# A change to a kernel

A Trainium2 kernel in raw Bass. Each change is traced through the code before it is run; then its result is given, and at the end why.

## The inputs

The reference program's inputs, by name, type and shape:

~~~text
x: float32 [16, 112, 256]
ctx_1024: float32 [16, 375, 256]
mask_Bx1xSxS2_ff1: float32 [16, 1, 112, 375]
g_xattn: float32 [2]
g_ffn: float32 [2]
L0_xattn_Wq: float32 [256, 1024]
L0_xattn_Wk: float32 [256, 1024]
L0_xattn_Wv: float32 [256, 1024]
L0_xattn_Wo: float32 [1024, 256]
L0_xattn_bo: float32 [256]
L0_ffn_w_gate: float32 [768, 256]
L0_ffn_w_up: float32 [768, 256]
L0_ffn_w_down: float32 [256, 768]
L1_xattn_wq_w: float32 [256, 256]
L1_xattn_wq_b: float32 [256]
L1_xattn_wk_w: float32 [256, 256]
L1_xattn_wk_b: float32 [256]
L1_xattn_wv_w: float32 [256, 256]
L1_xattn_wv_b: float32 [256]
L1_xattn_wo_w: float32 [256, 256]
L1_xattn_wo_b: float32 [256]
L1_ffn_norm_weight: float32 [256]
L1_ffn_router_w: float32 [8, 256]
L1_ffn_sw1: float32 [256, 1024]
L1_ffn_sb1: float32 [1024]
L1_ffn_sw2: float32 [1024, 256]
L1_ffn_sb2: float32 [256]
L1_ffn_ew1: float32 [8, 256, 1024]
L1_ffn_eb1: float32 [8, 1024]
L1_ffn_ew2: float32 [8, 1024, 256]
L1_ffn_eb2: float32 [8, 256]
~~~

## The kernel

This version passes the check below. Parts that the changes do not touch are left out, as marked.

~~~python
import concourse.bass as bass
from concourse import mybir
from contextlib import ExitStack
F32 = mybir.dt.float32
F16 = mybir.dt.float16
U32 = mybir.dt.uint32
I32 = mybir.dt.int32
I16, U16 = mybir.dt.int16, mybir.dt.uint16
ALU = mybir.AluOpType
ACT = mybir.ActivationFunctionType
AX = mybir.AxisListType
B, S, D, NC = 16, 112, 256, 375
# ... lines 13 to 23 left out
E = 8
# ... lines 25 to 59 left out
def clear_semaphores(nc):
    used = sorted(nc.released_uncleared_semaphores)
# ... lines 62 to 83 left out
def norm_phase(nc, tag, x_res, ident32, xh, xl, n_out=None, rms_w=None, quant=None, weights=((), 0), start=None,
               quantiser=None):
    with ExitStack() as ctx:
# ... lines 87 to 191 left out
        def _(act):
            def split(i):
                src, hi, lo = loads[i]
                st = stage[:, i % SB, 0:hi.free_size()]
                act.wait_ge(arrived[i % SB], 16 * (i // SB + 1))
                nc.scalar.activation(st, st, ACT.Copy, scale=WS).then_inc(scaled, 1)
                act.wait_ge(scaled, i + 1)
                nc.scalar.activation(hi, st, ACT.Copy).then_inc(w_hi, 1)
            for i in range(min(2, len(loads))):
                split(i)
# ... lines 202 to 207 left out
            for i in range(2, len(loads)):
                split(i)
# ... lines 210 to 242 left out
def attention0_phase(nc, A, x_res, xh, xl, ident32, tanh_g, ctx16, start):
    SC = float(DH0) ** -0.5 / (WS * WS)
    PW = 384
    with ExitStack() as ctx:
# ... lines 247 to 301 left out
        assert len(NUMBER) == len(SEQUENCE) == B * 19
# ... lines 303 to 804 left out
def attention1_phase(nc, A, x_res, xh, xl, ident32, ident16, tanh_g, ctx16, out, kept):
# ... lines 806 to 811 left out
    with ExitStack() as ctx:
# ... lines 813 to 865 left out
        assert len(SEQUENCE) == B * 7
# ... lines 867 to 1112 left out
                nc.vector.tensor_tensor(on[:].rearrange("p (h d) -> p h d", h=H), o[:, :, 0:DH1],
                                        rinv[:].unsqueeze(2).to_broadcast([S, H, DH1]), ALU.mult).then_inc(o_ready, 1)
            dve.wait_ge(bias_ready, 1)
            dve.wait_ge(own_made, 6)
            for par in range(2):
                nc.vector.tensor_scalar(bias_q[:, par, :], bias[:, 0, :], own[:, par:par + 1], None, ALU.mult
                                        ).then_inc(bias_ready, 1)
            nc.vector.tensor_scalar(bo_g[:], bo[:], tanh_g[0:S, 1:2], None, ALU.mult).then_inc(bo_scaled, 1)
            link(nc.vector.tensor_scalar(gate[:], tanh_g[0:S, 1:2], 1.0 / (WS * WS), None, ALU.mult))
            dve.wait_ge(zeroed, CONSTS)
            for name, b in FIRST:
                low(name, b)
            for g in range(SLOTS):
                if g < G:
                    maxima(g)
                for name, b in slot_job(g):
                    low(name, b)
                if 0 <= g - 2 < G and (g - 2) % NP == NP - 1:
                    normalise((g - 2) // NP)
def moe_front_phase(nc, A, x_all, xh, xl, ident32, tanh_g, w1, w2, tile_expert, tile_b1, pick, share, target, xt32,
                    xt_in, rows, out, kept, y, stored):
    LAG, RING = 3, 4
    NW = 4 * (E + 1)
    SHARED = E - 1
    with ExitStack() as ctx:
        sb, ps, sem = make_allocators(nc, ctx)
        norm = x_all[0:S]
        where = norm[:].rearrange("p t d -> p (t d)").bitcast(F16)
        at_row = where[:, 0:2 * B * 128].rearrange("p (n r) -> p n r", r=128)
        at_tile = where[:, 2 * B * 128:2 * B * (128 + 3 * MAXT)].rearrange("p (n a m) -> p n a m", a=3, m=MAXT)
        stage = sb("m_stage", [128, LB, CH])
        stats, mv = sb("m_stats", [S, B, 6]), sb("m_mv", [S, B, 2])
        small = sb("m_small", [S, 8, B])
        nw, nws = sb("m_nw", [128, KD]), sb("m_nws", [128, KD])
        rw32, rw = sb("m_rw32", [128, KD, E]), sb("m_rw", [128, KD, 2, E], F16)
        b2 = sb("m_b2", [E + 1, 2, D], F16)
        wT = sb("m_wT", [E + 1, 2, B, S], F16)
        lg, prob = sb("m_lg", [S, B, E]), sb("m_prob", [S, B, E])
        top, idx = sb("m_top", [S, B, 8]), sb("m_idx", [S, B, 8], U32)
        idxf = sb("m_idxf", [S, B, 2])
        num_e, num_t = sb("m_num_e", [128, E]), sb("m_num_t", [128, MAXT])
        den, rden = sb("m_den", [S, B]), sb("m_rden", [S, B])
        hot = sb("m_hot", [S, 2, B, E])
        both = sb("m_both", [S, B, E], F16)
        part = sb("m_part", [S, 2, B])
        part16 = sb("m_part16", [S, 2, 2, B], F16)
        pos_tile, pos_row = sb("m_pos_tile", [S, 2, B]), sb("m_pos_row", [S, 2, B], F16)
        token, lane = sb("m_token", [S, 2, B], F16), sb("m_lane", [S, 128], F16)
        found_token, unfilled = sb("m_found_token", [128, MAXT]), sb("m_unfilled", [128, MAXT])
        tile_hot = sb("m_tile_hot", [128, MAXT, E])
        wts, tmp = sb("m_wts", [S, B, E]), sb("m_tmp", [S, B, E])
        before, ones = sb("m_before", [S, 128], F16), sb("m_ones", [S, 128], F16)
        sums = sb("m_sums", [128, 2, B, E])
        count = sb("m_count", [128, B, E])
        tiles, ends, base = sb("m_tiles", [128, E]), sb("m_ends", [128, 2, E]), sb("m_base", [128, E])
        slot, pos = sb("m_slot", [S, B, E]), sb("m_pos", [S, 2, B])
        tile_ex = sb("m_tile_ex", [128, MAXT])
        digit, packed = sb("m_digit", [1, MAXT]), sb("m_packed", [1, NPACK])
        b1 = sb("m_b1", [128, E + 1, HC1])
        bsel = sb("m_bsel", [128, MAXT, E])[:]
        reach = bsel[:, :, 0:E - 1]
        gate = sb("m_gate", [S, 1])
        h32 = sb("m_h32", [128, 2, GW])
        hh, hl = sb("m_hh", [128, RING, GW], F16), sb("m_hl", [128, RING, GW], F16)
        b2_32 = y[0][0:E + 1, 0, :]
        p1 = ps("m_p1", [128, 2, 512])
        p2 = ps("m_p2", [128, TG, 512])
        px = ps("m_px", [128, 2, 512])
        names = ("consts", "small_in", "stat_chain", "var_ready", "std_ready", "scale_ready", "normed", "normed_act",
                 "nw_ready", "rw_hi", "rw_ready", "x_transposed", "x_hi", "x_lo", "logits", "summed", "exp_done",
                 "chain", "both_ready", "ranked", "wts_ready", "wt_moved", "wt_hi", "wt_lo", "b2_hi", "b2_ready",
                 "parts_ready", "rows_placed", "tiles_placed", "located", "index_ready", "rows_out",
                 "numbered", "w_hi", "w_lo", "up_done", "relu_done", "h_hi", "h_lo",
                 "down_done", "bias_chain", "added", "gate_made")
        (consts, small_in, stat_chain, var_ready, std_ready, scale_ready, normed, normed_act, nw_ready, rw_hi,
         rw_ready, x_transposed, x_hi, x_lo, logits, summed, exp_done, chain, both_ready, ranked, wts_ready,
         wt_moved, wt_hi, wt_lo, b2_hi, b2_ready, parts_ready, rows_placed, tiles_placed, located, index_ready,
         rows_out, numbered, w_hi, w_lo, up_done, relu_done,
         h_hi, h_lo, down_done, bias_chain, added, gate_made) = (sem(f"m_{n}") for n in names)
        arrived = [sem(f"m_w_in{i}") for i in range(LB)]
# ... lines 1193 to 1200 stand in the diff
            return (E if c < 4 else c // 4 - 1), c % 4
        def place(part, c):
            e, q = source(c)
            e = SHARED if e == E else e
            if q < KD:
                return w1[part][q][:, e, :]
            return w2[:, e, 4 * (q - KD):4 * (q - KD) + 4, part, :]
        def staged(c):
            e, q = source(c)
            st = stage[:, c % LB, :]
            return st if q < KD else st.rearrange("p (j n) -> p j n", n=D)
        def scale_of(c):
            e, q = source(c)
            return nws[:, q:q + 1] if q < KD else WS
        @block.sync
        def _(sp):
            sp.dma_start(nw[:], A["norm_wT"]).then_inc(small_in, 16)
            sp.dma_start(rw32[:], A["router_wT"]).then_inc(small_in, 16)
            sp.dma_start(b2_32, A["b2"]).then_inc(small_in, 16)
            sp.dma_start(b1[:], A["b1T"]).then_inc(small_in, 16)
            def store_rows(g):
                if g < NG // 2:
                    sp.wait_ge(normed, TG * (g + 1))
                else:
                    sp.wait_ge(normed_act, TG * (g + 1 - NG // 2))
                sp.dma_start(rows.rearrange("(t p) d -> p t d", p=S)[:, g * TG:(g + 1) * TG], norm[:, g * TG:(g + 1) * TG]
                             ).then_inc(rows_out, 16)
            for c in range(NW):
                if c in (3, 4):
                    store_rows(2 * (c - 3))
                    store_rows(2 * (c - 3) + 1)
                wait(sp, w_lo, c - LB + 1)
                e, q = source(c)
                sp.dma_start(stage[:, c % LB, :], A["w"][e][:, q * CH:(q + 1) * CH]).then_inc(arrived[c % LB], 16)
        @block.gpsimd
        def _(pool):
            nc.gpsimd.memset(before[:], 1.0).then_inc(numbered, 1)
            pool.wait_ge(numbered, 1)
            nc.gpsimd.affine_select(out=before[:], in_=before[:], compare_op=ALU.is_gt, fill=0.0, base=0,
                                    pattern=[[1, 128]], channel_multiplier=-1).then_inc(consts, 1)
            nc.gpsimd.memset(ones[:], 1.0).then_inc(consts, 1)
            nc.gpsimd.iota(num_e[:], pattern=[[1, E]], base=0, channel_multiplier=0,
                           allow_small_or_imprecise_dtypes=True).then_inc(consts, 1)
            nc.gpsimd.iota(num_t[:], pattern=[[1, MAXT]], base=0, channel_multiplier=0,
                           allow_small_or_imprecise_dtypes=True).then_inc(consts, 1)
            nc.gpsimd.memset(wT[:, 1], 0.0).then_inc(consts, 1)
            nc.gpsimd.memset(wT[:, 0], 1.0).then_inc(consts, 1)
            nc.gpsimd.iota(token[:], pattern=[[0, 2], [S, B]], base=1, channel_multiplier=1,
                           allow_small_or_imprecise_dtypes=True).then_inc(consts, 1)
            nc.gpsimd.iota(lane[:], pattern=[[1, 128]], base=0, channel_multiplier=0,
                           allow_small_or_imprecise_dtypes=True).then_inc(consts, 1)
            pool.wait_ge(rows_out, 16 * NG)
            def add_shared(g):
                pool.wait_ge(added, TG * (g + 1))
                nc.gpsimd.dma_start(out[g * TG:(g + 1) * TG].rearrange("t p d -> p t d"), y[g % 2], accum_op=ALU.add
                                    ).then_inc(stored[g % 2], 16)
            add_shared(0)
            pool.wait_ge(index_ready, 1)
            pool.wait_ge(located, 1)
            for i in range(XR):
                nc.gpsimd.indirect_dma_start(xt32[:, i, :], None, rows,
                                             bass.IndirectOffsetOnAxis(pick[:, i:i + 1], 0)).then_inc(xt_in[i], 16)
            for g in range(1, NG):
                add_shared(g)
            for i in range(XR):
                pool.wait_ge(xt_in[i], 16)
        @block.tensor
        def _(pe):
            def transpose(g):
                if g < 2:
                    pe.wait_ge(normed, TG * (g + 1))
                else:
                    pe.wait_ge(normed_act, TG * (g - 1))
                for k in range(KD):
                    j = g * KD + k
                    wait(pe, x_lo, j - 3)
                    for i in range(TG):
                        mm = nc.tensor.transpose(p2[:, j % 4, i * S:(i + 1) * S],
                                                 norm[:, g * TG + i, k * 128:(k + 1) * 128], ident32[0:S, 0:S])
                    mm.then_inc(x_transposed, 1)
# ... lines 1281 to 1340 left out
                        mm = nc.tensor.matmul(p2[0:S, i, 0:D], a[:, r, ii], w2[:, SHARED, j, b, :],
                                              start=(j == 0 and part == 0), stop=False)
                    if j == HC1 - 1:
                        for part, (a, b) in enumerate(((0, 0), (0, 1), (1, 0))):
                            mm = nc.tensor.matmul(p2[0:S, i, 0:D], wT[:, a, g * TG + i, :], b2[:, b], start=False,
                                                  stop=(part == 2))
                mm.then_inc(down_done, 1)
            for g in range(NG):
                transpose(g)
                if g < NG - 1:
                    up(g)
            route()
            for n in range(LAG, STEPS + LAG):
                if n < STEPS:
                    up(n)
                second(n - LAG)
                if n == RANK_AT:
                    rank()
                if n == MOVE_AT:
                    move_weights()
                if n == FIND_AT:
                    find()
        @block.scalar
        def _(act):
            def split(c):
                act.wait_ge(arrived[c % LB], 16 * (c // LB + 1))
                if c >= NW - 4 + KD:
                    act.wait_ge(down_done, STEPS)
                elif c >= NW - 4:
                    act.wait_ge(up_done, STEPS)
                nc.scalar.activation(place(0, c), staged(c), ACT.Copy, scale=scale_of(c)).then_inc(w_hi, 1)
            def high_x(g):
                for k in range(KD):
                    j = g * KD + k
                    act.wait_ge(x_transposed, j + 1)
                    nc.scalar.activation(xh[:, k, g * GW:(g + 1) * GW], p2[:, j % 4, 0:GW], ACT.Copy).then_inc(x_hi, 1)
            def hidden(n):
                j = n % HC1
                act.wait_ge(up_done, n + 1)
                wait(act, h_lo, n - 1)
                nc.scalar.activation(h32[:, n % 2, :], p1[:, n % 2, 0:GW], ACT.Relu, bias=b1[:, E, j:j + 1],
                                     scale=1.0 / WS).then_inc(relu_done, 1)
                act.wait_ge(relu_done, n + 1)
                wait(act, down_done, n - RING + 1)
                nc.scalar.activation(hh[:, n % RING, :], h32[:, n % 2, :], ACT.Copy).then_inc(h_hi, 1)
            act.wait_ge(small_in, NSMALL)
            nc.scalar.activation(nws[:], nw[:], ACT.Copy, scale=WS).then_inc(nw_ready, 1)
            act.wait_ge(nw_ready, 1)
            for k in range(KD):
                nc.scalar.activation(rw[:, k, 0, :], rw32[:, k, :], ACT.Copy, scale=nws[:, k:k + 1]).then_inc(rw_hi, 1)
            split(0)
            act.wait_ge(var_ready, 1)
            nc.scalar.activation(small[:, 1, :], small[:, 0, :], ACT.Sqrt).then_inc(std_ready, 1)
            split(1)
            act.wait_ge(var_ready, 2)
            nc.scalar.activation(small[:, 4, :], small[:, 3, :], ACT.Sqrt).then_inc(std_ready, 1)
            nc.scalar.activation(b2[:, 0], b2_32, ACT.Copy, scale=WS).then_inc(b2_hi, 1)
            act.wait_ge(scale_ready, 1)
            act.wait_ge(kept, 16 * B)
            for t in range(HALF, B):
                nc.scalar.activation(norm[:, t, 0:D], norm[:, t, 0:D], ACT.Identity, bias=small[:, 7, t:t + 1],
                                     scale=small[:, 6, t:t + 1]).then_inc(normed_act, 1)
                if t % 4 == 3:
                    high_x(t // 4 - 2)
            high_x(2)
            hidden(0)
            high_x(3)
            hidden(1)
            split(2)
            act.wait_ge(summed, 1)
            nc.scalar.activation(prob[:], lg[:], ACT.Exp, scale=-1.0 / WS).then_inc(exp_done, 1)
            hidden(2)
            split(3)
            for n in range(3, STEPS):
                hidden(n)
                for c in CHUNKS.get(n, ()):
                    split(c)
                if n == MOVE_AT:
                    act.wait_ge(consts, 8)
                    for g in range(NG):
# ... lines 1421 to 1427 stand in the diff
            def split(c):
                dve.wait_ge(w_hi, c + 1)
                nc.vector.scalar_tensor_tensor(out=place(1, c), in0=staged(c), scalar=scale_of(c), in1=place(0, c),
                                               op0=ALU.mult, op1=ALU.subtract).then_inc(w_lo, 1)
            def low_x(g):
                for k in range(KD):
                    j = g * KD + k
                    dve.wait_ge(x_hi, j + 1)
                    nc.vector.tensor_tensor(xl[:, k, g * GW:(g + 1) * GW], p2[:, j % 4, 0:GW],
                                            xh[:, k, g * GW:(g + 1) * GW], ALU.subtract).then_inc(x_lo, 1)
            def low(n):
                dve.wait_ge(h_hi, n + 1)
                nc.vector.tensor_tensor(hl[:, n % RING, :], h32[:, n % 2, :], hh[:, n % RING, :], ALU.subtract
                                        ).then_inc(h_lo, 1)
            def add(g):
                dve.wait_ge(down_done, g * HC1 + HC1)
                wait(dve, stored[g % 2], 16 * (g // 2))
                for i in range(TG):
                    nc.vector.tensor_scalar(y[g % 2][:, i, :], p2[0:S, i, 0:D], gate[:], None, ALU.mult).then_inc(added, 1)
            def move_low():
                for g in range(NG):
                    dve.wait_ge(wt_hi, g + 1)
                    nc.vector.tensor_tensor(wT[0:E, 1, g * TG:(g + 1) * TG, :].rearrange("p t s -> p (t s)"),
                                            px[0:E, g % 2, 0:GW],
                                            wT[0:E, 0, g * TG:(g + 1) * TG, :].rearrange("p t s -> p (t s)"),
                                            ALU.subtract).then_inc(wt_lo, 1)
            stat = Chain(dve, stat_chain)
            link = Chain(dve, chain)
            bias = Chain(dve, bias_chain)
            var, std, rstd, var2, std2, r2, scale, shift = (small[:, i, :] for i in range(8))
            def reciprocal_root(v, root, out_, n):
                dve.wait_ge(std_ready, n)
                stat(nc.vector.reciprocal(out_, root))
                stat(nc.vector.tensor_tensor(tmp[:, :, 0], out_, out_, ALU.mult))
                stat(nc.vector.tensor_tensor(tmp[:, :, 0], tmp[:, :, 0], v, ALU.mult))
                stat(nc.vector.tensor_scalar(tmp[:, :, 0], tmp[:, :, 0], -0.5, 1.5, ALU.mult, ALU.add))
                stat(nc.vector.tensor_tensor(out_, out_, tmp[:, :, 0], ALU.mult))
            for i in range(PACK):
                last = nc.vector.memset(digit[:, i:MAXT:PACK], float(8 ** i))
            for t in range(B):
                last = nc.vector.bn_stats(stats[:, t, :], norm[:, t, 0:D])
            stat(last)
            for t in range(B):
                last = nc.vector.bn_aggr(mv[:, t, :], stats[:, t, :])
            stat(last)
            nc.vector.tensor_scalar(var, mv[:, :, 1], 1e-5, None, ALU.add).then_inc(var_ready, 1)
            dve.wait_ge(nw_ready, 1)
            dve.wait_ge(rw_hi, KD)
            for k in range(KD):
                last = nc.vector.scalar_tensor_tensor(out=rw[:, k, 1, :], in0=rw32[:, k, :], scalar=nws[:, k:k + 1],
                                                      in1=rw[:, k, 0, :], op0=ALU.mult, op1=ALU.subtract)
            last.then_inc(rw_ready, 1)
            reciprocal_root(var, std, rstd, 1)
            stat(nc.vector.tensor_tensor(tmp[:, :, 1], rstd, rstd, ALU.mult))
            stat(nc.vector.tensor_tensor(tmp[:, :, 1], tmp[:, :, 1], mv[:, :, 1], ALU.mult))
            nc.vector.tensor_scalar(var2, tmp[:, :, 1], 1e-8, None, ALU.add).then_inc(var_ready, 1)
            dve.wait_ge(b2_hi, 1)
            nc.vector.scalar_tensor_tensor(out=b2[:, 1], in0=b2_32, scalar=WS, in1=b2[:, 0], op0=ALU.mult,
                                           op1=ALU.subtract).then_inc(b2_ready, 1)
            dve.wait_ge(var_ready, 2)
            reciprocal_root(var2, std2, r2, 2)
            stat(nc.vector.tensor_tensor(scale, rstd, r2, ALU.mult))
            nc.vector.scalar_tensor_tensor(out=shift, in0=mv[:, :, 0], scalar=-1.0, in1=scale, op0=ALU.mult,
                                           op1=ALU.mult).then_inc(scale_ready, 1)
            dve.wait_ge(kept, 16 * B)
            for t in range(HALF):
                nc.vector.tensor_scalar(norm[:, t, 0:D], norm[:, t, 0:D], mv[:, t, 0:1], small[:, 6, t:t + 1],
                                        ALU.subtract, ALU.mult).then_inc(normed, 1)
            split(0)
            low_x(0)
            split(1)
            low_x(1)
            low_x(2)
            nc.vector.tensor_scalar(gate[:], tanh_g[0:S, 3:4], 1.0 / WS, None, ALU.mult).then_inc(gate_made, 1)
            low_x(3)
            split(2)
            low(0)
            dve.wait_ge(logits, 1)
            pr = px[0:S, 0, 0:2 * B * E].rearrange("p (t a e) -> p t a e", t=B, a=2)
            link(nc.vector.tensor_copy(tmp[:], pr[:, :, 1, :]))
            nc.vector.tensor_tensor(lg[:], tmp[:], pr[:, :, 0, :], ALU.add).then_inc(summed, 1)
            low(1)
            dve.wait_ge(exp_done, 1)
            link(nc.vector.tensor_scalar(lg[:], prob[:], 1.0, None, ALU.add))
            link(nc.vector.reciprocal(prob[:], lg[:]))
            low(2)
            split(3)
            for t in range(B):
                last = nc.vector.max(top[:, t, :], prob[:, t, :])
            link(last)
            for t in range(B):
                last = nc.vector.max_index(idx[:, t, :], top[:, t, :], prob[:, t, :])
            link(last)
            low(3)
            link(nc.vector.tensor_copy(idxf[:], idx[:, :, 0:2]))
            dve.wait_ge(consts, 8)
            for i in range(2):
                nc.vector.tensor_tensor(hot[:, i], num_e[0:S].unsqueeze(1).to_broadcast([S, B, E]),
                                        idxf[:, :, i:i + 1].to_broadcast([S, B, E]), ALU.is_equal)
            link(nc.vector.tensor_tensor(den[:], top[:, :, 0], top[:, :, 1], ALU.add))
            nc.vector.tensor_tensor(both[:], hot[:, 0], hot[:, 1], ALU.add).then_inc(both_ready, 1)
# ... lines 1529 to 1535 stand in the diff
            link(nc.vector.tensor_tensor(tmp[:], hot[:, 1], part[:, 1].unsqueeze(2).to_broadcast([S, B, E]),
                                         ALU.mult))
            nc.vector.tensor_tensor(wts[:], wts[:], tmp[:], ALU.add).then_inc(wts_ready, 1)
            link(nc.vector.tensor_copy(part16[:, 0], part[:]))
            link(nc.vector.tensor_tensor(part16[:, 1], part[:], part16[:, 0], ALU.subtract))
            low(5)
            dve.wait_ge(ranked, 1)
            link(nc.vector.tensor_copy(count[:], px[:, 1, B * E:2 * B * E].rearrange("p (t e) -> p t e", t=B)))
            nc.vector.tensor_copy(slot[:], px[0:S, 1, 0:B * E].rearrange("p (t e) -> p t e", t=B))
            src, turn = count[:], 0
            for step in (1, 2, 4, 8):
                dst = sums[:, turn]
                nc.vector.tensor_copy(dst[:, 0:step], src[:, 0:step])
                link(nc.vector.tensor_tensor(dst[:, step:], src[:, step:], src[:, 0:B - step], ALU.add))
# ... lines 1550 to 1556 stand in the diff
            run, turn = tiles[:], 0
            for step in (1, 2, 4):
                dst = ends[:, turn]
                nc.vector.tensor_copy(dst[:, 0:step], run[:, 0:step])
                link(nc.vector.tensor_tensor(dst[:, step:], run[:, step:], run[:, 0:E - step], ALU.add))
                run, turn = dst, 1 - turn
            low(7)
            nc.vector.tensor_tensor(tmp[:], src[0:S], count[0:S], ALU.subtract)
            link(nc.vector.tensor_tensor(base[:], run, tiles[:], ALU.subtract))
            link(nc.vector.tensor_tensor(slot[:], slot[:], tmp[:], ALU.add))
# ... lines 1567 to 1573 stand in the diff
                link(nc.vector.tensor_reduce(pos[:, i], tmp[:], AX.X, ALU.add))
            link(nc.vector.tensor_scalar(pos_tile[:], pos[:], -63.5, 1.0 / 128.0, ALU.add, ALU.mult))
            link(nc.vector.tensor_scalar(pos_tile[:], pos_tile[:], MAGIC, None, ALU.add))
            link(nc.vector.tensor_scalar(pos_tile[:], pos_tile[:], -MAGIC, None, ALU.add))
            nc.vector.scalar_tensor_tensor(out=pos_row[:], in0=pos_tile[:], scalar=-128.0, in1=pos[:], op0=ALU.mult,
                                           op1=ALU.add).then_inc(parts_ready, 1)
            low(9)
            dve.wait_ge(rows_out, 16 * NG)
            dve.wait_ge(x_transposed, NG * KD)
            dve.wait_ge(parts_ready, 1)
            link(nc.vector.tensor_tensor(at_tile[:, :, 0], num_t[0:S].unsqueeze(1).to_broadcast([S, 2 * B, MAXT]),
                                         pos_tile[:].rearrange("p i t -> p (i t)").unsqueeze(2).to_broadcast(
                                             [S, 2 * B, MAXT]), ALU.is_equal))
            def place_tile(a, value):
                nc.vector.tensor_tensor(at_tile[:, :, a], at_tile[:, :, 0], value.rearrange("p i t -> p (i t)").unsqueeze(
                    2).to_broadcast([S, 2 * B, MAXT]), ALU.mult).then_inc(tiles_placed, 1)
            def place_row(i):
                nc.vector.tensor_tensor(at_row[:, i * B:(i + 1) * B, :], lane[:].unsqueeze(1).to_broadcast([S, B, 128]),
                                        pos_row[:, i, :].unsqueeze(2).to_broadcast([S, B, 128]), ALU.is_equal
                                        ).then_inc(rows_placed, 1)
            dve.wait_ge(gate_made, 1)
            for n in range(10, STEPS + LAG + 1):
                if n < STEPS:
                    low(n)
                for c in CHUNKS.get(n, ()):
                    split(c)
                if n % HC1 == LAG and n > LAG:
                    add(n // HC1 - 1)
                if n == 10:
                    place_tile(1, part16[:, 0])
                    place_tile(2, part16[:, 1])
                if n == 11:
                    place_tile(0, token[:])
                if n in (12, 13):
                    place_row(n - 12)
                if n == FIND_AT + 2:
                    bias(nc.vector.tensor_tensor(reach, num_t[:].unsqueeze(2).to_broadcast([128, MAXT, E - 1]),
                                                 run[:, 0:E - 1].unsqueeze(1).to_broadcast([128, MAXT, E - 1]),
                                                 ALU.is_ge))
                    bias(nc.vector.tensor_reduce(tile_ex[:], reach, AX.X, ALU.add))
                    bias(nc.vector.tensor_tensor(tile_hot[:], num_e[:].unsqueeze(1).to_broadcast([128, MAXT, E]),
                                                 tile_ex[:].unsqueeze(2).to_broadcast([128, MAXT, E]), ALU.is_equal))
                if n == FIND_AT + 1:
                    dve.wait_ge(located, 1)
                    bias(nc.vector.tensor_copy(found_token[:], px[:, 1, 0:MAXT]))
                    bias(nc.vector.tensor_copy(share[:], px[:, 1, MAXT:2 * MAXT]))
                    nc.vector.tensor_scalar(pick[:], found_token[:], -1.0, 0.0, ALU.add, ALU.max).then_inc(index_ready, 1)
                    bias(nc.vector.tensor_tensor(share[:], share[:], px[:, 1, 2 * MAXT:3 * MAXT], ALU.add))
                    nc.vector.tensor_scalar(share[:], share[:], tanh_g[:, 3:4], 1.0 / WS, ALU.mult, ALU.mult)
                    bias(nc.vector.tensor_scalar(unfilled[:], found_token[:], 0.0, float(T + 1), ALU.is_equal, ALU.mult))
                    nc.vector.scalar_tensor_tensor(out=target[:], in0=found_token[:], scalar=-1.0, in1=unfilled[:],
                                                   op0=ALU.add, op1=ALU.add)
                if n == FIND_AT + 3:
                    bias(nc.vector.tensor_tensor(digit[:], digit[:], tile_ex[0:1, :], ALU.mult))
                    bias(nc.vector.tensor_reduce(packed[:], digit[:].rearrange("p (a b) -> p a b", b=PACK), AX.X,
                                                 ALU.add))
                    nc.vector.tensor_copy(tile_expert[:], packed[:])
                j = n - FIND_AT - 4
                if 0 <= j < HC1:
                    bias(nc.vector.tensor_tensor(bsel, tile_hot[:],
                                                 b1[:, 0:E, j].unsqueeze(1).to_broadcast([128, MAXT, E]), ALU.mult))
                    bias(nc.vector.tensor_reduce(tile_b1[:, :, j], bsel, AX.X, ALU.add))
            for c in range(NW - 2, NW):
                split(c)
def routed_experts_phase(nc, w1, w2, tile_expert, tile_b1, pick, share, target, xt32, xt_in, rows, out, stored, ident32):
    HR, YR = 3, 3
    LAG = 2
    with ExitStack() as ctx:
        sb, ps, sem = make_allocators(nc, ctx)
        xth, xtl = sb("e_xth", [128, 2, D], F16), sb("e_xtl", [128, 2, D], F16)
        h32 = sb("e_h32", [128, 4, 512])
        hh, hl = sb("e_hh", [128, HR, FF1], F16), sb("e_hl", [128, HR, FF1], F16)
        y, half = sb("e_y", [128, YR, D]), sb("e_half", [128, 2, D])
        px = ps("e_px", [128, 2, 512])
        p1 = ps("e_p1", [128, 4, 512])
        p2 = ps("e_p2", [128, 2, 512])
        names = ("x_transposed", "x_hi", "x_lo", "up_done", "relu_done", "h_hi", "h_lo", "down_done", "half_ready",
                 "y_ready", "y_out")
        (x_transposed, x_hi, x_lo, up_done, relu_done, h_hi, h_lo, down_done, half_ready, y_ready,
         y_out) = (sem(f"e_{n}") for n in names)
# ... lines 1654 to 1863 left out
~~~

## The check

Each version is built for the chip and then run in the instruction-level simulator with its race detector on. The run must end, and the outputs must be finite and agree with the reference within bounds. A version can fail by a data race, a semaphore race, a deadlock, NaN or inf, wrong values, a read of memory that it has not written, or a refusal by the build. The simulator fills memory that was never written with NaN and refuses most reads of bytes that still belong to an earlier tile.

## Change 1, to the kernel above

~~~diff
--- before.py
+++ after.py
@@ -1193,8 +1193,10 @@
         NSMALL = 16 * 4
         STEPS = NG * HC1
         RANK_AT, MOVE_AT, FIND_AT, COUNTED = 5, 8, 14, 15
-        CHUNKS = {4: [4], 6: [5], 8: [6], STEPS: [29], STEPS + 1: [30], STEPS + 2: [31], STEPS + 3: [32, 33]}
-        CHUNKS.update({n: [n - 3] for n in range(10, STEPS)})
+        CHUNKS = {n: [n - 6] for n in range(10, 21)}
+        CHUNKS.update({n: [(3 * n) // 2 - 16 + i for i in range(1 + n % 2)] for n in range(21, STEPS)})
+        CHUNKS.update({STEPS + 2: [32], STEPS + 3: [33]})
+        assert [c for n in sorted(CHUNKS) for c in CHUNKS[n]] == list(range(4, 34))
         HALF = B // 2
         block = ctx.enter_context(nc.Block())
         def source(c):
@@ -1421,7 +1423,7 @@
                         act.wait_ge(wt_moved, g + 1)
                         nc.scalar.activation(wT[0:E, 0, g * TG:(g + 1) * TG, :].rearrange("p t s -> p (t s)"),
                                              px[0:E, g % 2, 0:GW], ACT.Copy).then_inc(wt_hi, 1)
-            for c in range(STEPS - 3, NW):
+            for c in range(NW - 4, NW):
                 split(c)
         @block.vector
         def _(dve):
@@ -1529,7 +1531,6 @@
             link(nc.vector.tensor_scalar(den[:], den[:], 1e-6, None, ALU.add))
             link(nc.vector.reciprocal(rden[:], den[:]))
             low(4)
-            split(4)
             link(nc.vector.tensor_tensor(part[:], top[:, :, 0:2].rearrange("p t i -> p i t"),
                                          rden[:].unsqueeze(1).to_broadcast([S, 2, B]), ALU.mult))
             nc.vector.tensor_tensor(wts[:], hot[:, 0], part[:, 0].unsqueeze(2).to_broadcast([S, B, E]), ALU.mult)
@@ -1550,7 +1551,6 @@
                 src, turn = dst, 1 - turn
             assert link.n == COUNTED + 3
             low(6)
-            split(5)
             link(nc.vector.tensor_scalar(tiles[:], src[:, B - 1], 63.5, 1.0 / 128.0, ALU.add, ALU.mult))
             link(nc.vector.tensor_scalar(tiles[:], tiles[:], MAGIC, None, ALU.add))
             link(nc.vector.tensor_scalar(tiles[:], tiles[:], -MAGIC, None, ALU.add))
@@ -1567,7 +1567,6 @@
             link(nc.vector.scalar_tensor_tensor(out=slot[:], in0=base[0:S].unsqueeze(1).to_broadcast([S, B, E]),
                                                 scalar=128.0, in1=slot[:], op0=ALU.mult, op1=ALU.add))
             low(8)
-            split(6)
             move_low()
             for i in range(2):
                 link(nc.vector.tensor_tensor(tmp[:], hot[:, i], slot[:], ALU.mult))
~~~

### Trace

1. The diff, hunk by hunk.
- Hunk 1: `CHUNKS` is rebuilt and an assert is added. It moves the step at which most of the table's `split(c)` run on ACT and DVE; it touches `arrived`, `w_hi`, `w_lo`, `stage` slots `c % LB`, `w1`, `w2`.
- Hunk 2: the ACT tail starts at `NW - 4` instead of `STEPS - 3`.
- Hunks 3 to 5: the DVE loses the inline `split(4)`, `split(5)`, `split(6)`, each with its `dve.wait_ge(w_hi, c + 1)`.

2. Constants. `NW = 4 * (E + 1)` = 36. The old table gives chunks 7 to `STEPS - 4` from the update and then `STEPS: [29]`, so `STEPS` = 32. `NG` = 4 (four `store_rows` calls), so `HC1` = 8. `KD` = 2 from D = 256. `LB` is defined in lines left out.

3. Does the assert hold? n = 10..20 gives chunks 4..14. n = 21: 31 − 16 = 15, two chunks, [15, 16]. n = 22: 33 − 16 = [17]. n = 23: [18, 19]. n = 30: 45 − 16 = [29]. n = 31: 46 − 16 = [30, 31]. Then 34: [32], 35: [33]. The list is 4..33, as asserted.

4. Does each engine split every chunk once, in rising order? ACT: 0 to 3 inline, 4..31 in `range(3, STEPS)`, tail 32..35. Keys 34 and 35 lie outside its loop. DVE: 0 to 3 inline, `range(10, STEPS + LAG + 1)` covers n = 10..35 and so chunks 4..33, tail 34, 35. The counts behind `w_hi >= c + 1` and `w_lo >= c - LB + 1` still name chunk c and chunk c − LB.

5. Slot reuse. The load of chunk c waits `wait(sp, w_lo, c - LB + 1)`: DVE has read the slot, after `w_hi` showed ACT had. ACT waits `arrived[c % LB]` for `16 * (c // LB + 1)`. Both are unchanged and close the reuse whatever the step.

6. A cycle? At step n ACT runs `hidden(n)`, needing `h_lo >= n - 1`, then its splits. DVE runs `low(n)`, needing `h_hi >= n + 1`, then its splits. At n = 21 with the worst case LB = 2: ACT `split(15)` needs DVE `split(13)` (step 19), and `split(16)` needs `split(14)` (step 20), which needs only earlier ACT work. At n = 31, chunks 30 and 31 need 28 and 29, from steps 29 and 30. The passing code stages [32, 33] together and tails 29..35 on ACT. DVE `split(32)` at n = 34 needs `up_done >= 32`, reached once PE issues `up(31)`; 34 and 35 need `down_done >= 32`, with `add(2)` already at n = 27. No wait points forward.

7. Overwrite of the shared weights. Chunks 32..35 land on `SHARED` = 7, over chunks 0..3; the `up_done` and `down_done` waits in ACT `split` are keyed on c and survive. Chunks 4..31 go to experts 0..6, which the printed PE lines of this phase do not read. The readers of later phases are left out.

8. What did the removed waits order? `w_hi >= 5, 6, 7` told DVE that ACT had passed steps 4, 6, 8. The following `low(5)`, `low(7)` wait on `h_hi` from later ACT instructions. After `low(8)`, `move_low` has its own `wt_hi` waits, and ACT writes `wT[0:E, 0]` after `act.wait_ge(consts, 8)`. On ACT, the moved waits on `arrived` guard only `stage`. SP's `store_rows` at c = 3, 4 waits on `normed` and `normed_act`, and at most on `w_lo` of chunks 0..3, which stay early; `dve.wait_ge(rows_out, 16 * NG)` is therefore met without chunk 4.

9. New neighbours on DVE. The Trainium skill, VectorE: DVE Perf Modes, states that a same-engine read after a write needs a semaphore. `low(4)` now precedes the write of `part` from `top` and `rden`; `link(nc.vector.reciprocal(rden[:], den[:]))` chains `rden`. `low(6)` precedes the `tiles` op reading `src`, chained by the last `link` of the prefix loop; the unchained copy `dst[:, 0:step]` is not column B − 1. `low(8)` precedes `move_low`, which waits on `wt_hi`. `low` touches only `hl`, `h32`, `hh`. The splits are not linked, so `link.n == COUNTED + 3` is unaffected. In the loop, consecutive splits write disjoint places and wait on `w_hi` each.

10. PE waits keyed on `w_lo` lie in the left-out lines; `up(0)` and `second` use chunks 0..3, whose positions did not move.

11. Weighing. Coverage and order are complete on both engines, no cycle appears, and no removed wait was the only guard found. The riskiest new access is the two-chunk step refilling `stage`, closed by `wait(sp, w_lo, c - LB + 1)` and the `arrived` wait. The version should pass.

Verdict before the run: it passes the check (chance of passing: 90 in 100).

### Result

The version passed the check. It also gave the right result on a Trainium2 chip.

## Why change 1 passed

A near version deadlocked:

~~~text
DeadlockException: Deadlock detected!
simulate(): machine quiescent with 37 timeline(s) still parked — deadlock:
  core 0 I-23504: parked on SemWait { wait: SyncWait { sync_type: semaphore, id: 108, ant_name: Some("m_w_lo"), wait_mode: sem_ge_imm, wait_value: Some(5), wait_reg: None }, receive_overhead_ns: 0 }
  core 0 I-23575: parked on SemWait { wait: SyncWait { sync_type: semaphore, id: 138, ant_name: Some("m_added"), wait_mode: sem_ge_imm, wait_value: Some(4), wait_reg: None }, receive_overhead_ns: 8 }
[cut]
~~~

From that version to this one:

~~~diff
--- before.py
+++ after.py
@@ -1532,5 +1532,4 @@
             link(nc.vector.reciprocal(rden[:], den[:]))
             low(4)
-            split(4)
             link(nc.vector.tensor_tensor(part[:], top[:, :, 0:2].rearrange("p t i -> p i t"),
                                          rden[:].unsqueeze(1).to_broadcast([S, 2, B]), ALU.mult))
@@ -1553,5 +1552,4 @@
             assert link.n == COUNTED + 3
             low(6)
-            split(5)
             link(nc.vector.tensor_scalar(tiles[:], src[:, B - 1], 63.5, 1.0 / 128.0, ALU.add, ALU.mult))
             link(nc.vector.tensor_scalar(tiles[:], tiles[:], MAGIC, None, ALU.add))
@@ -1570,5 +1568,4 @@
                                                 scalar=128.0, in1=slot[:], op0=ALU.mult, op1=ALU.add))
             low(8)
-            split(6)
             move_low()
             for i in range(2):
~~~

The change holds because ACT and DVE still split chunks 0 to 35 once each in rising order, and no DVE split stands ahead of a `low` that ACT needs before producing that chunk. The rule comes from the code: DVE `split(c)` blocks on `dve.wait_ge(w_hi, c + 1)`, and ACT `hidden(n)` blocks on `wait(act, h_lo, n - 1)`.

The tightest place was the inline `split(4)` after `low(4)`. The new table `{n: [n - 6] for n in range(10, 21)}` moves ACT's `split(4)` to step 10, behind `hidden(10)`, which needs `h_lo >= 9`. In the near version DVE stops at `split(4)` for `w_hi >= 5` with `h_lo` at 5, after `low(0)` to `low(4)`. ACT passes `hidden(6)` at the latest and cannot pass `hidden(7)`, which needs `h_lo >= 6`, so `w_hi` stays at 4.

The message fits. I-23504 waits for `m_w_lo` to reach 5, likely SP's `wait(sp, w_lo, c - LB + 1)`, while only chunks 0 to 3 have raised it to 4. I-23575 waits for `m_added` to reach 4, likely Pool's `add_shared(0)`, since `add(0)` lies later in the DVE stream. The DVE and ACT waits are not among the printed lines of the message; they follow from the code.

In the original kernel, `4: [4], 6: [5], 8: [6]` put ACT's splits just ahead of those three lines. Removing the three lines together with those table entries avoids the cycle.

The trace in hindsight. The forecast was right. Steps 4 and 6 decided it: both engines cover chunks 0 to 35 in order, and no split waits on a later step. The recount confirms `STEPS` = 32 and the list 4 to 33. The trace did not state that keeping the three inline splits would have deadlocked, which the near version shows. Steps 2 and 6 rested on `LB`, defined in left-out lines, with LB = 2 assumed as the worst case. Steps 7 and 10 rested on left-out PE lines and later-phase readers, and step 9 on the unprinted `Chain`. The pass settles these doubts for the check, and the chip run gave the right result.

To carry over. When a schedule table moves a producer's step later, check every hand-placed consumer wait outside the table-driven loop: none may sit ahead of an increment that the producer needs before it reaches the moved step.
